# A change to a kernel

A Trainium2 kernel in Tile for eight cores. Each change is traced through the code before it is run; then its result is given, and at the end why.

## The inputs

From the reference program:

~~~python
kernel_name = 'mk_decoder_preln_d1_seqx_r2_84d666'
~~~

The reference program's inputs, by name, type and shape, before any split over the cores:

~~~text
x: bfloat16 [16, 100, 512]
ctx_1024: bfloat16 [16, 722, 512]
L0_attn_WQ: bfloat16 [512, 2048]
L0_attn_bQ: bfloat16 [2048]
L0_attn_WK: bfloat16 [512, 512]
L0_attn_bK: bfloat16 [512]
L0_attn_WV: bfloat16 [512, 2048]
L0_attn_bV: bfloat16 [2048]
L0_attn_WO: bfloat16 [512, 512]
L0_attn_bO: bfloat16 [512]
L0_attn_sink_scalars: bfloat16 [64]
L0_attn_v_nulls: bfloat16 [64, 32]
L0_xattn_Wq: bfloat16 [512, 512]
L0_xattn_bq: bfloat16 [512]
L0_xattn_Wk: bfloat16 [512, 512]
L0_xattn_bk: bfloat16 [512]
L0_xattn_Wv: bfloat16 [512, 512]
L0_xattn_bv: bfloat16 [512]
L0_xattn_Wo: bfloat16 [512, 512]
L0_xattn_bo: bfloat16 [512]
L0_ffn_w_freq_real: bfloat16 [512, 512]
L0_ffn_w_freq_imag: bfloat16 [512, 512]
L0_ffn_bias: bfloat16 [512]
~~~

## The kernel

This version passes the check below.

~~~python
import numpy as np
import ml_dtypes
import concourse.bass as bass
from concourse import mybir
F32 = mybir.dt.float32
BF = mybir.dt.bfloat16
ALU = mybir.AluOpType
ACTF = mybir.ActivationFunctionType
AX = mybir.AxisListType
T = 100
KV = 722
HK = 361
NB = 2
BIG = float(2**40)
NEG = -30000.0
SCALE = float(1.0 / np.sqrt(np.float32(32.0)))
def input_shard_spec():
    ax = ("core_a", "core_b", "hbm")
    return {"x": (ax, None, None), "ctx_1024": (ax, None, None)}
def _tables():
    bf = ml_dtypes.bfloat16
    t = {}
    p = np.arange(128)
    rm = np.zeros((128, 128), np.float32)
    for i in range(64):
        rm[2 * i + 1, 2 * i] = -1.0
        rm[2 * i, 2 * i + 1] = 1.0
    bones = (p[:, None] // 32 == p[None, :] // 32).astype(np.float32)
    d = p % 32
    inv = 1.0 / 10000.0 ** (2.0 * (d // 2) / 32.0)
    ang = np.arange(T)[None, :] * inv[:, None]
    eye = np.eye(128, dtype=np.float32)
    t["pa"] = np.concatenate([eye, -eye, rm, bones, np.cos(ang), np.sin(ang)], 1).astype(np.float32).astype(bf)
    q = np.arange(T)[:, None]
    k = np.arange(T)[None, :]
    dist = q - k
    masks = np.stack([(dist >= g) & (dist < h) for h, g in [(16, 0), (128, 16), (128, 0)]], 0)
    mb = np.where(masks, 0.0, NEG)
    zb = np.where((~masks).any(-1), 0.0, NEG)
    t["pb"] = np.concatenate(
        [
            mb.transpose(1, 0, 2).reshape(T, 300),
            mb.transpose(2, 0, 1).reshape(T, 300),
            (~masks).astype(np.float32).transpose(2, 0, 1).reshape(T, 300),
            np.repeat(zb.T[:, :, None], 16, 2).reshape(T, 48),
        ],
        1,
    ).astype(np.float32).astype(bf)
    sel = np.zeros((33, 10, T), np.float32)
    for r, row in enumerate((0, 1, 2, 3, 4, 32, 5, 6, 7, 8)):
        sel[row, r, :] = 4.0 if r == 3 else 1.0
    t["sel"] = sel.astype(bf)
    ne = np.zeros((33, 48, 101), np.float32)
    for h in range(48):
        ne[h % 16, h, :] = -1.0
    t["negE"] = ne.astype(bf)
    n = np.arange(512)
    w = 2 * np.pi * ((n[:, None] * n[None, :]) % 512) / 512.0
    co, si = np.cos(w), np.sin(w)
    def cut(ms, width):
        a = np.stack([m.reshape(4, 128, 512 // width, width) for m in ms], 0)
        return a.transpose(3, 2, 1, 0, 4).reshape(512 // width, 128, -1).astype(np.float32).astype(bf)
    t["fq"] = cut([co, si, -co], 128)
    t["fm"] = cut([co, si], 256)
    return t
def kernel(tc, ins, outs):
    nc = tc.nc
    out = outs[0]
    dram = {k: nc.inline_tensor(v, name="tb_" + k) for k, v in _tables().items()}
    with (
        tc.sbuf_pool(name="const", bufs=1) as cp,
        tc.sbuf_pool(name="work", bufs=2) as wp,
        tc.sbuf_pool(name="topk", bufs=3) as kp,
        tc.psum_pool(name="ps", bufs=1) as pp,
    ):
        lane = {"mode": 0, "n": 0}
        def b1(shape, dtype=F32, name="b1", tag="bx"):
            if lane["mode"] == 0:
                tag = ("b1", "bx")[lane["n"] % 2]
                lane["n"] += 1
            full = pp.tile([128, 512] if dtype == F32 else [128, 1024], dtype, name=name, tag=tag, bufs=2)
            n = int(np.prod(shape[1:]))
            v = full[0 : shape[0], 0:n]
            if len(shape) == 3:
                v = v.rearrange("p (a b) -> p a b", a=shape[1])
            elif len(shape) == 4:
                v = v.rearrange("p (a b c) -> p a b c", a=shape[1], b=shape[2])
            return v
        def b2(name, tag):
            return pp.tile([128, 2, 512], F32, name=name, tag=tag, bufs=1)
        nc.scalar.preload_act_table_set("natural_log_exp_and_others")
        pid = nc.sync.partition_id()
        x_sb = cp.tile([T, NB, 512], BF, name="x_sb")
        nc.sync.dma_start(out=x_sb[:, 0, :], in_=ins["x"][0])
        def load_const(k, eng):
            a = dram[k]
            tl = cp.tile(list(a.shape), BF, name="c_" + k)
            eng.dma_start(out=tl[:], in_=a[:])
            return tl
        def load_w(name, c0, c1, tag, eng, slot=None):
            tl = cp.tile([128, 4, c1 - c0], BF, name=tag, tag=slot or tag)
            eng.dma_start(out=tl[:], in_=ins[name][:, c0:c1].rearrange("(c p) o -> p c o", p=128))
            return tl
        def tload_w(name, tag):
            tl = cp.tile([128, 4, 512], BF, name=tag)
            nc.sync.dma_start_transpose(out=tl[:], in_=ins[name][:, :])
            return tl
        pa = load_const("pa", nc.sync)
        ident, nident, rot, bones = (pa[:, i * 128 : (i + 1) * 128] for i in range(4))
        cosT = pa[:, 512 : 512 + T]
        sinT = pa[:, 512 + T : 512 + 2 * T]
        wk = load_w("L0_attn_WK", 0, 512, "wk", nc.sync)
        wq = [load_w("L0_attn_WQ", 0, 512, "wq0", nc.sync)]
        pb = load_const("pb", nc.sync)
        wv = [load_w("L0_attn_WV", 0, 512, "wv0", nc.sync)]
        negE = load_const("negE", nc.sync)
        for i in (1, 2):
            wq.append(load_w("L0_attn_WQ", i * 512, (i + 1) * 512, f"wq{i}", nc.sync))
            wv.append(load_w("L0_attn_WV", i * 512, (i + 1) * 512, f"wv{i}", nc.sync))
        maskb = pb[:, 0:300].rearrange("p (a k) -> p a k", a=3)
        maskbT = pb[:, 300:600].rearrange("p (a k) -> p a k", a=3)
        nmaskT = pb[:, 600:900].rearrange("p (a k) -> p a k", a=3)
        zb = pb[:, 900:948]
        brow = cp.tile([33, 512], BF, name="brow")
        nc.gpsimd.memset(brow[:], 0.0)
        sel = load_const("sel", nc.scalar)
        def brows(r0, name, nr):
            nc.scalar.dma_start(out=brow[r0 : r0 + nr, :], in_=ins[name][0 : nr * 512].rearrange("(r o) -> r o", r=nr))
        brows(8, "L0_attn_bK", 1)
        brows(5, "L0_attn_bQ", 3)
        brows(0, "L0_attn_bV", 3)
        brows(3, "L0_attn_bO", 1)
        brows(4, "L0_ffn_bias", 1)
        rowt = cp.tile([24, 128], BF, name="rowt")
        def rows(r0, name, n0, n1):
            nr = (n1 - n0) // 128
            nc.gpsimd.dma_start(
                out=rowt[r0 : r0 + nr, :], in_=ins[name][n0:n1].rearrange("(r p) -> r p", p=128)
            )
        va = [cp.tile([101, 48, 33], BF, name=f"va{b}") for b in range(NB)]
        nc.gpsimd.memset(va[0][:, :, 32:33], 1.0)
        sinkrow = cp.tile([33, 48], BF, name="sinkrow")
        nc.gpsimd.dma_start(out=sinkrow[32:33, :], in_=ins["L0_attn_sink_scalars"][0:48][None, :])
        sinkb = cp.tile([T, 48], BF, name="sinkb")
        nc.gpsimd.dma_start(out=sinkb[:], in_=ins["L0_attn_sink_scalars"][0:48].partition_broadcast(T))
        kz = [[cp.tile([128, 4, T], BF, name=f"kz{b}{j}") for j in range(4)] for b in range(NB)]
        for j in range(4):
            nc.gpsimd.memset(kz[0][j][:], 0.0)
        nc.gpsimd.dma_start(out=va[0][100:101, :, 0:32], in_=ins["L0_attn_v_nulls"][0:48, :][None, :, :])
        rows(0, "L0_xattn_bq", 0, 512)
        rows(4, "L0_xattn_bk", 0, 512)
        rows(8, "L0_xattn_bv", 0, 512)
        rows(12, "L0_attn_bV", 1536, 2048)
        nc.gpsimd.dma_start(
            out=rowt[16:20, :],
            in_=ins["L0_attn_v_nulls"][48:64, :].rearrange("(r j) d -> r (j d)", j=4),
        )
        nc.gpsimd.dma_start(
            out=rowt[20:24, :].rearrange("r (j d) -> r j d", d=32),
            in_=ins["L0_attn_sink_scalars"][48:64].rearrange("(r j) -> r j", j=4)[:, :, None].to_broadcast([4, 4, 32]),
        )
        ctxT = [cp.tile([128, 4, 736], BF, name=f"ctxT{b}") for b in range(NB)]
        xwkT = tload_w("L0_xattn_Wk", "xwkT")
        nc.sync.dma_start_transpose(out=ctxT[0][:, :, 0:720], in_=ins["ctx_1024"][0][0:720, :])
        xwqT = tload_w("L0_xattn_Wq", "xwqT")
        wv.append(load_w("L0_attn_WV", 1536, 2048, "wv3", nc.sync))
        wo = load_w("L0_attn_WO", 0, 512, "wo", nc.sync)
        nc.sync.dma_start(out=x_sb[:, 1, :], in_=ins["x"][1])
        xwvT = tload_w("L0_xattn_Wv", "xwvT")
        nc.sync.dma_start_transpose(out=ctxT[1][:, :, 0:720], in_=ins["ctx_1024"][1][0:720, :])
        xwoT = tload_w("L0_xattn_Wo", "xwoT")
        ctail = cp.tile([2, NB, 512], BF, name="ctail")
        nc.gpsimd.dma_start(out=ctail[:], in_=ins["ctx_1024"][:, 720:722, :].rearrange("b k c -> k b c"))
        xbo = cp.tile([33, 512], BF, name="xbo")
        nc.gpsimd.dma_start(out=xbo[32:33, :], in_=ins["L0_xattn_bo"][:][None, :])
        nc.gpsimd.dma_start(out=va[1][100:101, :, 0:32], in_=ins["L0_attn_v_nulls"][0:48, :][None, :, :])
        for j in range(4):
            nc.gpsimd.memset(kz[1][j][:], 0.0)
        nc.gpsimd.memset(va[1][:, :, 32:33], 1.0)
        pcol = cp.tile([128, 24], F32, name="pcol")
        bqs = cp.tile([128, 4], F32, name="bqs")
        zt = cp.tile([T, 48], F32, name="zt")
        c3a = cp.tile([128, 4], F32, name="c3a")
        o3c = cp.tile([128, 4], F32, name="o3c")
        def do_tanh(dst, src, tmp):
            nc.scalar.activation(out=tmp, in_=src, func=ACTF.Exp, scale=2.0)
            nc.vector.tensor_scalar(out=tmp, in0=tmp, scalar1=1.0, scalar2=None, op0=ALU.add)
            nc.vector.reciprocal(tmp, tmp)
            nc.vector.tensor_scalar(out=dst, in0=tmp, scalar1=-2.0, scalar2=1.0, op0=ALU.mult, op1=ALU.add)
        def prep_sinks():
            th1 = cp.tile([T, 48], F32, name="th1")
            do_tanh(zt[:], sinkb[:], th1[:])
            nc.vector.tensor_tensor(out=zt[:], in0=zt[:], in1=zb, op=ALU.max)
            th2 = cp.tile([33, 48], F32, name="th2")
            do_tanh(negE[32:33, :, 100], sinkrow[32:33, :], th2[32:33, :])
        def prep_cols():
            pt = b1([128, 24], BF, "pcol_ps")
            nc.tensor.transpose(pt, rowt[:], ident[0:24, 0:24])
            nc.vector.tensor_copy(out=pcol[:], in_=pt)
            nc.vector.tensor_scalar(out=bqs[:], in0=pcol[:, 0:4], scalar1=SCALE, scalar2=None, op0=ALU.mult)
            ts3 = cp.tile([128, 4], F32, name="ts3")
            th3 = cp.tile([128, 4], F32, name="th3")
            do_tanh(ts3[:], pcol[:, 20:24], th3[:])
            mx3 = cp.tile([128, 4], F32, name="mx3")
            nc.vector.tensor_scalar(out=mx3[:], in0=ts3[:], scalar1=0.0, scalar2=None, op0=ALU.max)
            nc.scalar.activation(out=c3a[:], in_=mx3[:], func=ACTF.Exp, scale=-1.0)
            c3b = cp.tile([128, 4], F32, name="c3b")
            nc.vector.tensor_sub(c3b[:], ts3[:], mx3[:])
            nc.scalar.activation(out=c3b[:], in_=c3b[:], func=ACTF.Exp)
            z3 = cp.tile([128, 4], F32, name="z3")
            nc.vector.scalar_tensor_tensor(out=z3[:], in0=c3a[:], scalar=float(T), in1=c3b[:], op0=ALU.mult, op1=ALU.add)
            nc.vector.reciprocal(z3[:], z3[:])
            nc.vector.tensor_mul(c3a[:], c3a[:], z3[:])
            nc.vector.tensor_mul(c3b[:], c3b[:], z3[:])
            nc.vector.scalar_tensor_tensor(out=o3c[:], in0=pcol[:, 12:16], scalar=float(T), in1=c3a[:], op0=ALU.mult, op1=ALU.mult)
            nc.vector.tensor_mul(c3b[:], c3b[:], pcol[:, 16:20])
            nc.vector.tensor_add(o3c[:], o3c[:], c3b[:])
        def layernorm(src, dst, nm):
            st = wp.tile([T, 6], F32, name="st" + nm, tag="lnst")
            mv = wp.tile([T, 2], F32, name="mv" + nm, tag="lnmv")
            rs = wp.tile([T, 1], F32, name="rs" + nm, tag="lnrs")
            nc.vector.bn_stats(out=st[:], in_=src)
            nc.vector.bn_aggr(out=mv[:], in_=st[:])
            nc.vector.tensor_scalar(out=rs[:], in0=mv[:, 1:2], scalar1=1e-5, scalar2=None, op0=ALU.add)
            nc.scalar.activation(out=rs[:], in_=rs[:], func=ACTF.Ln)
            nc.scalar.activation(out=rs[:], in_=rs[:], func=ACTF.Exp, scale=-0.5)
            nc.vector.tensor_scalar(
                out=dst, in0=src, scalar1=mv[:, 0:1], scalar2=rs[:, 0:1], op0=ALU.subtract, op1=ALU.mult
            )
        def transpose4(src, dst, nm):
            ps = b1([128, 4, T], BF, "tp" + nm)
            for c in range(4):
                nc.tensor.transpose(ps[:, c, :], src[:, c * 128 : (c + 1) * 128], ident[0:T, 0:T])
            nc.vector.tensor_copy(out=dst, in_=ps)
        epsq = cp.tile([128, 1], F32, name="epsq")
        nc.vector.memset(epsq[:], float(np.finfo(np.float32).eps))
        onec = cp.tile([128, 1], BF, name="onec")
        nc.vector.memset(onec[:], 1.0)
        xT = [cp.tile([128, 4, T], BF, name=f"xT{b}") for b in range(NB)]
        qh = [cp.tile([128, 12, T], BF, name=f"qh{b}") for b in range(NB)]
        mxT = [[cp.tile([33, T], BF, name=f"mxT{b}{r}") for r in range(3)] for b in range(NB)]
        for b in range(NB):
            for r in range(3):
                nc.vector.memset(mxT[b][r][:], 0.0)
                nc.vector.memset(mxT[b][r][32:33, :], 1.0)
        x1 = [cp.tile([T, 512], F32, name=f"x1_{b}") for b in range(NB)]
        xs = [cp.tile([128, 4], BF, name=f"xs{b}") for b in range(NB)]
        obs = [[None] * 3 for b in range(NB)]
        def xprep(b):
            xn = wp.tile([T, 512], BF, name="xn", tag="xn")
            layernorm(x_sb[:, b, :], xn[:], f"a{b}")
            transpose4(xn, xT[b][:], f"a{b}")
            ps = b1([128, 4], F32, "xsps")
            for c in range(4):
                nc.tensor.matmul(ps[:, c : c + 1], lhsT=xn[:, c * 128 : (c + 1) * 128], rhs=onec[0:T, :], start=True, stop=True)
            nc.vector.tensor_copy(out=xs[b][:], in_=ps)
            yield
        pend = {}
        def qk_a(b, w, row, un):
            ps = b1([128, 4, T], F32, "qkps")
            for g in range(4):
                for c in range(4):
                    nc.tensor.matmul(
                        ps[:, g, :], lhsT=w[:, c, g * 128 : (g + 1) * 128], rhs=xT[b][:, c, :], start=(c == 0), stop=False
                    )
                nc.tensor.matmul(
                    ps[:, g, :], lhsT=brow[:, g * 128 : (g + 1) * 128], rhs=sel[:, row, :], start=False, stop=True
                )
            a = wp.tile([128, 4, T], BF, name="qka", tag="qka", bufs=3)
            nc.scalar.copy(out=a[:], in_=ps)
            sq = wp.tile([128, 4, T], BF, name="qksq", tag="qksq", bufs=3)
            nc.scalar.activation(out=sq[:], in_=ps, func=ACTF.Square)
            pend[b, un] = (a, sq)
            yield
        def qk_b(b, un):
            a, sq = pend.pop((b, un))
            rt = b1([128, 4, T], F32, "rt")
            nc.tensor.matmul(rt, lhsT=rot, rhs=a[:], start=True, stop=True)
            ss = b1([128, 4, T], F32, "ss")
            nc.tensor.matmul(ss, lhsT=bones, rhs=sq[:], start=True, stop=True)
            rs = wp.tile([128, 4, T], F32, name="qkrs", tag="qkrs", bufs=2)
            if un is None:
                nc.scalar.activation(out=rs[:], in_=ss, func=ACTF.Ln)
            else:
                nc.scalar.activation(out=rs[:], in_=ss, func=ACTF.Ln, scale=1.0 / 32.0, bias=epsq[:, 0:1])
            rsb = wp.tile([128, 4, T], BF, name="qkrsb", tag="qkrsb", bufs=2)
            nc.scalar.activation(out=rsb[:], in_=rs[:], func=ACTF.Exp, scale=-0.5)
            c4 = cosT[:, None, :].to_broadcast([128, 4, T])
            s4 = sinT[:, None, :].to_broadcast([128, 4, T])
            t1 = wp.tile([128, 4, T], BF, name="qkt1", tag="qkt1", bufs=2)
            nc.vector.tensor_tensor(out=t1[:], in0=a[:], in1=c4, op=ALU.mult)
            t2 = wp.tile([128, 4, T], BF, name="qkt2", tag="qkt2", bufs=2)
            nc.vector.tensor_tensor(out=t2[:], in0=rt, in1=s4, op=ALU.mult)
            nc.vector.tensor_tensor(out=t1[:], in0=t1[:], in1=t2[:], op=ALU.add)
            if un is None:
                for j in range(4):
                    sl = slice(32 * j, 32 * j + 32)
                    eng = nc.gpsimd if b else nc.vector
                    eng.tensor_tensor(out=kz[b][j][sl], in0=t1[sl], in1=rsb[sl], op=ALU.mult)
            else:
                nc.vector.tensor_tensor(out=qh[b][:, un : un + 4, :], in0=t1[:], in1=rsb[:], op=ALU.mult)
            yield
        def values(b, br):
            ps = b1([T, 512], F32, "vps")
            for c in range(4):
                nc.tensor.matmul(ps, lhsT=xT[b][:, c, :], rhs=wv[br][:, c, :], start=(c == 0), stop=False)
            nc.tensor.matmul(ps, lhsT=sel[:, br, :], rhs=brow[:], start=False, stop=True)
            nc.scalar.copy(
                out=va[b][0:T, br * 16 : (br + 1) * 16, 0:32], in_=ps.rearrange("p (h d) -> p h d", d=32)
            )
            yield
        o3 = [cp.tile([128, 4], F32, name=f"o3{b}") for b in range(NB)]
        def branch3(b):
            ps = b1([128, 4], F32, "v3ps")
            for g in range(4):
                for c in range(4):
                    nc.tensor.matmul(
                        ps[:, g : g + 1], lhsT=wv[3][:, c, g * 128 : (g + 1) * 128], rhs=xs[b][:, c : c + 1],
                        start=(c == 0), stop=(c == 3),
                    )
            nc.vector.tensor_tensor(out=o3[b][:], in0=ps, in1=c3a[:], op=ALU.mult)
            nc.vector.tensor_tensor(out=o3[b][:], in0=o3[b][:], in1=o3c[:], op=ALU.add)
            yield
        e0s = {}
        def attn_s(b, br, wide):
            mxa = wp.tile([T, 16], F32, name="mxa", tag="mxa", bufs=2)
            step = 2 if wide else 1
            for g0 in range(0, 4, step):
                if wide:
                    full = b2("sps", ("s1", "s2")[g0 // 2])
                    pss = [full[0:T, w, 0 : 4 * T].rearrange("p (j t) -> p j t", j=4) for w in range(2)]
                else:
                    pss = [b1([T, 4, T], F32, "sps")]
                for w, ps in enumerate(pss):
                    g = g0 + w
                    nc.tensor.matmul(
                        ps, lhsT=ident[0:T, 0:T], rhs=maskb[:, br : br + 1, :].to_broadcast([T, 4, T]),
                        start=True, stop=False,
                    )
                    for j in range(4):
                        nc.tensor.matmul(
                            ps[:, j, :], lhsT=qh[b][:, br * 4 + g, :], rhs=kz[b][j][:, g, :], start=False, stop=(j == 3)
                        )
                if wide:
                    nc.vector.tensor_reduce(
                        out=mxa[:, g0 * 4 : g0 * 4 + 8].rearrange("p (w j) -> p w j", w=2),
                        in_=full[0:T, :, 0 : 4 * T].rearrange("p w (j t) -> p w j t", j=4), axis=AX.X, op=ALU.max,
                    )
                else:
                    nc.vector.tensor_reduce(out=mxa[:, g0 * 4 : g0 * 4 + 4], in_=pss[0], axis=AX.X, op=ALU.max)
                yield
            mxb = wp.tile([T, 16], BF, name="mxb", tag="mxb")
            nc.vector.tensor_tensor(out=mxb[:], in0=mxa[:], in1=zt[:, br * 16 : br * 16 + 16], op=ALU.max)
            pst = b1([16, T], BF, "mxtps")
            nc.tensor.transpose(pst, mxb[:], ident[0:T, 0:T])
            nc.vector.tensor_copy(out=mxT[b][br][0:16, :], in_=pst)
            e0 = wp.tile([T, 16], F32, name="e0", tag="e0", bufs=3)
            nc.scalar.activation(out=e0[:], in_=mxb[:], func=ACTF.Exp, scale=-1.0)
            e0s[b, br] = e0
            yield
        def attn_o(b, br):
            e0 = e0s.pop((b, br))
            ob = wp.tile([T, 16, 32], BF, name=f"ob{br}", tag=f"ob{br}", bufs=1)
            obs[b][br] = ob
            pts = []
            def st(g):
                un = br * 4 + g
                ps = b1([101, 4, T], F32, "stps")
                for j in range(4):
                    nc.tensor.matmul(
                        ps[:, j, :], lhsT=negE[:, un * 4 + j, :], rhs=mxT[b][br][:], start=(j == 0), stop=False,
                        skip_group_check=True,
                    )
                nc.tensor.matmul(
                    ps[0:T], lhsT=ident[0:T, 0:T], rhs=maskbT[:, br : br + 1, :].to_broadcast([T, 4, T]),
                    start=False, stop=False, skip_group_check=True,
                )
                for j in range(4):
                    nc.tensor.matmul(
                        ps[0:T, j, :], lhsT=kz[b][j][:, g, :], rhs=qh[b][:, un, :], start=False, stop=(j == 3),
                        skip_group_check=True,
                    )
                pt_ = wp.tile([101, 4, T], BF, name="pT", tag="pT", bufs=4)
                nc.scalar.activation(out=pt_[:], in_=ps, func=ACTF.Exp)
                pts.append(pt_)
            def u(hf):
                h0 = br * 16 + hf * 8
                ups = b1([T, 8, 33], F32, "ups")
                nc.tensor.matmul(ups, lhsT=nmaskT[:, br, :], rhs=va[b][0:T, h0 : h0 + 8, :], start=True, stop=True)
                eu = wp.tile([T, 8, 33], BF, name="eu", tag="eu", bufs=2)
                nc.vector.tensor_tensor(
                    out=eu[:], in0=ups, in1=e0[:, hf * 8 : hf * 8 + 8, None].to_broadcast([T, 8, 33]), op=ALU.mult
                )
                return eu
            def o(hf, eu):
                h0 = br * 16 + hf * 8
                ops = b1([T, 8, 33], F32, "ops")
                nc.tensor.matmul(ops, lhsT=ident[0:T, 0:T], rhs=eu[:], start=True, stop=False)
                for h in range(8):
                    nc.tensor.matmul(
                        ops[:, h, :], lhsT=pts[hf * 2 + h // 4][:, h % 4, :], rhs=va[b][:, h0 + h, :], start=False,
                        stop=(h == 7),
                    )
                rz = wp.tile([T, 8], F32, name="rz", tag="rz")
                nc.vector.reciprocal(rz[:], ops[:, :, 32])
                nc.vector.tensor_tensor(
                    out=ob[:, hf * 8 : hf * 8 + 8, :], in0=ops[:, :, 0:32],
                    in1=rz[:, :, None].to_broadcast([T, 8, 32]), op=ALU.mult,
                )
            eu0 = u(0)
            st(0)
            yield
            st(1)
            yield
            eu1 = u(1)
            st(2)
            yield
            o(0, eu0)
            st(3)
            yield
            o(1, eu1)
            yield
        def attn_end(b):
            ot = b1([128, 4, T], F32, "otps")
            for g in range(4):
                for br in range(3):
                    nc.tensor.matmul(
                        ot[:, g, :], lhsT=obs[b][br][:].rearrange("p h d -> p (h d)")[:, g * 128 : (g + 1) * 128],
                        rhs=ident[0:T, 0:T], start=(br == 0), stop=(br == 2),
                    )
            oT = wp.tile([128, 4, T], BF, name="oT", tag="oT")
            nc.vector.tensor_tensor(
                out=oT[:], in0=ot, in1=o3[b][:, :, None].to_broadcast([128, 4, T]), op=ALU.add
            )
            ps = b1([T, 512], F32, "wops")
            nc.tensor.matmul(ps, lhsT=sel[:, 3, :], rhs=brow[:], start=True, stop=False)
            for c in range(4):
                nc.tensor.matmul(ps, lhsT=oT[:, c, :], rhs=wo[:, c, :], start=False, stop=(c == 3))
            nc.vector.scalar_tensor_tensor(
                out=x1[b][:], in0=ps, scalar=0.25, in1=x_sb[:, b, :], op0=ALU.mult, op1=ALU.add
            )
            yield
        def self_attn(b, wide):
            yield from xprep(b)
            yield from qk_a(b, wk, 9, None)
            yield from qk_a(b, wq[0], 6, 0)
            yield from qk_b(b, None)
            if b == 0:
                prep_sinks()
            yield from qk_a(b, wq[1], 7, 4)
            yield from qk_b(b, 0)
            yield from values(b, 0)
            yield from attn_s(b, 0, wide)
            yield from qk_a(b, wq[2], 8, 8)
            yield from qk_b(b, 4)
            yield from values(b, 1)
            yield from attn_s(b, 1, wide)
            yield from attn_o(b, 0)
            yield from qk_b(b, 8)
            yield from values(b, 2)
            yield from attn_s(b, 2, wide)
            yield from attn_o(b, 1)
            if b == 0:
                prep_cols()
                ctx_tail(0)
                for g in range(2):
                    ctx_k(0, g, ("s1", "s2")[g % 2])
            yield from branch3(b)
            yield from attn_o(b, 2)
            yield from attn_end(b)
        kT = [cp.tile([128, 4, KV], BF, name=f"kT{b}") for b in range(NB)]
        vx = [cp.tile([128, 6, 512], BF, name=f"vx{b}") for b in range(NB)]
        def ctx_tail(b):
            ps = b1([128, 4, 2], BF, "ctps")
            for c in range(4):
                nc.tensor.transpose(ps[:, c, :], ctail[0:2, b, c * 128 : (c + 1) * 128], ident[0:2, 0:2])
            nc.vector.tensor_copy(out=ctxT[b][:, :, 720:722], in_=ps)
        def ctx_k(b, g, tag):
            ps = b2("kps", tag)
            for hf in range(2):
                for c in range(4):
                    nc.tensor.matmul(
                        ps[:, hf, 0:HK], lhsT=xwkT[:, c, g * 128 : (g + 1) * 128],
                        rhs=ctxT[b][:, c, hf * HK : (hf + 1) * HK], start=(c == 0), stop=(c == 3),
                    )
            nc.scalar.activation(
                out=kT[b][:, g, :].rearrange("p (a k) -> p a k", a=2), in_=ps[:, :, 0:HK], func=ACTF.Identity,
                bias=pcol[:, 4 + g : 5 + g],
            )
        def ctx_v(b, m):
            n = min(128, KV - m * 128)
            ps = b1([n, 512], F32, "xvps")
            for c in range(4):
                nc.tensor.matmul(
                    ps, lhsT=ctxT[b][:, c, m * 128 : m * 128 + n], rhs=xwvT[:, c, :], start=(c == 0), stop=(c == 3)
                )
            nc.scalar.copy(out=vx[b][0:n, m, :], in_=ps)
        qz = [cp.tile([128, 4, 3, 4, 32], BF, name=f"qz{b}") for b in range(NB)]
        qr = cp.tile([128, 8 * 144], BF, name="qr")
        for b in range(NB):
            nc.gpsimd.memset(qz[b][:], 0.0)
        nc.gpsimd.memset(qr[:], 0.0)
        qrv = qr[:].rearrange("p (a n) -> p a n", n=144)
        def xq(b):
            xn = wp.tile([T, 512], BF, name="xn2", tag="xn")
            layernorm(x1[b][:], xn[:], f"b{b}")
            xnT = wp.tile([128, 4, T], BF, name="xnT", tag="xnT")
            transpose4(xn, xnT[:], f"b{b}")
            qt = wp.tile([128, 4, 4], BF, name="qt", tag="qt")
            for g in range(4):
                ps = b1([128, T], F32, "xqps")
                for c in range(4):
                    nc.tensor.matmul(
                        ps, lhsT=xwqT[:, c, g * 128 : (g + 1) * 128], rhs=xnT[:, c, :], start=(c == 0), stop=(c == 3)
                    )
                for j in range(4):
                    sl = slice(32 * j, 32 * j + 32)
                    src = ps[sl, 0:96].rearrange("p (i s) -> p i s", s=32)
                    if j % 2 or b:
                        nc.scalar.activation(
                            out=qz[b][sl, g, :, j, :], in_=src, func=ACTF.Identity, scale=SCALE, bias=bqs[sl, g : g + 1]
                        )
                    else:
                        nc.vector.tensor_scalar(
                            out=qz[b][sl, g, :, j, :], in0=src, scalar1=SCALE, scalar2=bqs[sl, g : g + 1],
                            op0=ALU.mult, op1=ALU.add,
                        )
                nc.vector.tensor_scalar(
                    out=qt[:, g, :], in0=ps[:, 96:100], scalar1=SCALE, scalar2=bqs[:, g : g + 1], op0=ALU.mult, op1=ALU.add
                )
            for j in range(4):
                sl = slice(32 * j, 32 * j + 32)
                nc.gpsimd.tensor_copy(out=qrv[sl, 4 * b : 4 * b + 4, 4 * j : 4 * j + 4], in_=qt[sl])
        es = [cp.tile([128, 768], BF, name=f"es{i}") for i in range(2)]
        for e in es:
            nc.gpsimd.memset(e[:, KV:768], 0.0)
        aoT = [cp.tile([128, 4, T], BF, name=f"aoT{b}") for b in range(NB)]
        cst = cp.tile([128, 2], F32, name="cst")
        nc.vector.memset(cst[:, 0:1], -1.0)
        nc.vector.memset(cst[:, 1:2], BIG)
        H2 = 181
        H3 = HK - H2
        WW = H2 + 24
        vio = cp.tile([128, 25, 3], F32, name="vio")
        def scores(ps, parts, more):
            for hf in range(2):
                for n, (lhs, kt) in enumerate(parts):
                    nc.tensor.matmul(
                        ps[:, hf, 0:HK], lhsT=lhs, rhs=kt[:, hf * HK : (hf + 1) * HK],
                        start=(n == 0), stop=(n == len(parts) - 1 and not more),
                    )
        def st_scores(t):
            s1 = b2("s1", "s1")
            scores(s1, t["parts"], False)
            s = kp.tile([128, 2, HK], F32, name="s", tag="s", bufs=4)
            nc.scalar.copy(out=s[:], in_=s1[:, :, 0:HK])
            t["s"] = s
        def st_fold(t):
            s = t["s"]
            hi = kp.tile([128, HK], F32, name="hi", tag="hi", bufs=2)
            nc.vector.tensor_tensor(out=hi[:], in0=s[:, 0, :], in1=s[:, 1, :], op=ALU.max)
            lo = kp.tile([128, HK], F32, name="lo", tag="lo", bufs=2)
            nc.gpsimd.tensor_tensor(out=lo[:], in0=s[:, 0, :], in1=hi[:], op=ALU.subtract)
            nc.gpsimd.tensor_tensor(out=lo[:], in0=lo[:], in1=s[:, 1, :], op=ALU.add)
            w = kp.tile([128, WW], F32, name="w", tag="w", bufs=3)
            nc.vector.tensor_tensor(out=w[:, 0:H3], in0=hi[:, 0:H3], in1=hi[:, H2:HK], op=ALU.max)
            nc.gpsimd.tensor_copy(out=w[:, H3:H2], in_=hi[:, H3:H2])
            lo2 = kp.tile([128, H3], F32, name="lo2", tag="lo2", bufs=2)
            if t["n"] % 2:
                nc.vector.tensor_tensor(out=lo2[:], in0=hi[:, 0:H3], in1=hi[:, H2:HK], op=ALU.min)
            else:
                nc.gpsimd.tensor_tensor(out=lo2[:], in0=hi[:, 0:H3], in1=w[:, 0:H3], op=ALU.subtract)
                nc.gpsimd.tensor_tensor(out=lo2[:], in0=lo2[:], in1=hi[:, H2:HK], op=ALU.add)
            t["w"], t["lo"], t["lo2"] = w, lo, lo2
        def st_top(t):
            w = t["w"]
            nc.vector.max(out=w[:, H2 : H2 + 8], in_=t["lo"][:])
            nc.vector.max(out=w[:, H2 + 8 : H2 + 16], in_=t["lo2"][:, 0 : H3 // 2])
            nc.vector.max(out=w[:, H2 + 16 : H2 + 24], in_=t["lo2"][:, H3 // 2 : H3])
            m8 = kp.tile([128, 32], F32, name="m8", tag="m8", bufs=2)
            v = kp.tile([128, WW], F32, name="v", tag="v", bufs=1)
            src = w
            for r in range(4):
                nc.vector.max(out=m8[:, 8 * r : 8 * r + 8], in_=src[:])
                if r < 3:
                    nc.vector.match_replace(
                        out=v[:], in_to_replace=m8[:, 8 * r : 8 * r + 8], in_values=src[:], imm_value=-3.0e38
                    )
                    src = v
            nc.gpsimd.tensor_tensor(
                out=vio[:, t["n"], :], in0=w[:, H2 + 7 : WW : 8], in1=m8[:, 31:32].to_broadcast([128, 3]), op=ALU.subtract
            )
            cut_bias(t, m8)
        def st_top_plain(t):
            s = t["s"][:].rearrange("p a k -> p (a k)")
            m8 = kp.tile([128, 32], F32, name="m8", tag="m8", bufs=2)
            v = cp.tile([128, KV], F32, name="vp", tag="wq0")
            src = s
            for r in range(4):
                nc.vector.max(out=m8[:, 8 * r : 8 * r + 8], in_=src)
                if r < 3:
                    nc.vector.match_replace(
                        out=v[:], in_to_replace=m8[:, 8 * r : 8 * r + 8], in_values=src, imm_value=-3.0e38
                    )
                    src = v[:]
            cut_bias(t, m8)
        def cut_bias(t, m8):
            bt = kp.tile([128, 4], F32, name="bt", tag="bt", bufs=4)
            nc.vector.tensor_tensor(out=bt[:, 0:2], in0=m8[:, 0:32:31], in1=cst[:], op=ALU.mult)
            nc.gpsimd.tensor_tensor(out=bt[:, 2:3], in0=bt[:, 0:1], in1=m8[:, 31:32], op=ALU.add)
            nc.gpsimd.tensor_scalar(
                out=bt[:, 3:4], in0=bt[:, 2:3], scalar1=BIG * 2.0**-22, scalar2=bt[:, 1:2], op0=ALU.mult, op1=ALU.add
            )
            t["bt"] = bt
        def st_exp(t):
            bt = t["bt"]
            r_ = kp.tile([128, 2, HK], BF, name="r", tag="r", bufs=2)
            nc.scalar.activation(out=r_[:], in_=t["s"][:], func=ACTF.Relu, scale=-BIG, bias=bt[:, 3:4])
            s2 = b2("s2", "s2")
            scores(s2, t["parts"], True)
            for hf in range(2):
                nc.tensor.matmul(s2[:, hf, 0:HK], lhsT=nident, rhs=r_[:, hf, :], start=False, stop=True)
            e = es[t["n"] % 2]
            z = kp.tile([128, 2], F32, name="z", tag="z", bufs=2)
            nc.scalar.activation(
                out=e[:, 0:KV].rearrange("p (a k) -> p a k", a=2), in_=s2[:, :, 0:HK], func=ACTF.Exp, bias=bt[:, 0:1],
                accum_out=z[:, 0:1],
            )
            nc.vector.reciprocal(z[:, 1:2], z[:, 0:1])
            dg = kp.tile([128, 128], BF, name="dg", tag="dg", bufs=2)
            nc.gpsimd.tensor_scalar(out=dg[:], in0=ident, scalar1=z[:, 1:2], scalar2=1.0, op0=ALU.mult, op1=ALU.mult)
            t["e"], t["dg"] = e, dg
        def st_pv(t):
            e, dg = t["e"], t["dg"]
            pT = kp.tile([128, 6, 128], BF, name="xpT", tag="xpT", bufs=2)
            for hf in range(2):
                ps = b1([128, 3, 128], F32, "ptps", "b1")
                for c in range(3):
                    cc = hf * 3 + c
                    nc.tensor.matmul(ps[:, c, :], lhsT=e[:, cc * 128 : (cc + 1) * 128], rhs=dg[:], start=True, stop=True)
                nc.scalar.copy(out=pT[:, 3 * hf : 3 * hf + 3, :], in_=ps)
            if t["kind"] is not None:
                b, g, i = t["kind"]
                oz = b1([128, 32], F32, "oz", "b1")
                for j in range(4):
                    sl = slice(32 * j, 32 * j + 32)
                    for c in range(6):
                        n = min(128, KV - c * 128)
                        nc.tensor.matmul(
                            oz[sl, :], lhsT=vx[b][0:n, c, (4 * g + j) * 32 : (4 * g + j + 1) * 32], rhs=pT[0:n, c, sl],
                            start=(c == 0), stop=(c == 5),
                        )
                nc.scalar.copy(out=aoT[b][:, g, 32 * i : 32 * i + 32], in_=oz)
                return
            o = b1([128, 8, 16], F32, "or", "b1")
            for a in range(8):
                b, g = a // 4, a % 4
                for c in range(6):
                    n = min(128, KV - c * 128)
                    nc.tensor.matmul(
                        o[:, a, :], lhsT=vx[b][0:n, c, g * 128 : (g + 1) * 128], rhs=pT[0:n, c, a * 16 : (a + 1) * 16],
                        start=(c == 0), stop=(c == 5),
                    )
            for j in range(4):
                sl = slice(32 * j, 32 * j + 32)
                for b in range(NB):
                    (nc.vector.tensor_copy if b else nc.scalar.copy)(
                        out=aoT[b][sl, :, 96:100], in_=o[sl, 4 * b : 4 * b + 4, 4 * j : 4 * j + 4]
                    )
        def ffn_q(part):
            ps = b1([128, 4, 128], F32, "fqps")
            pairs = [(ff["wfr"], 0), (ff["wfi"], 1)] if part == 0 else [(ff["wfr"], 1), (ff["wfi"], 2)]
            for m in range(4):
                n = 0
                for w, f in pairs:
                    for c in range(4):
                        nc.tensor.matmul(
                            ps[:, m, :], lhsT=w[:, c, m * 128 : (m + 1) * 128], rhs=ff["fq"][:, c, f, :],
                            start=(n == 0), stop=(n == 7),
                        )
                        n += 1
                yield
            nc.scalar.copy(out=ff["q"][:, part], in_=ps)
            yield
        def ffn_m():
            ps = b1([128, 256], F32, "fmps")
            n = 0
            for part in range(2):
                for c in range(4):
                    nc.tensor.matmul(
                        ps, lhsT=ff["q"][:, part, c, :], rhs=ff["fm"][:, c, part, :], start=(n == 0), stop=(n == 7)
                    )
                    n += 1
            ml = cp.tile([128, 256], BF, name="ml")
            nc.scalar.mul(out=ml[:], in_=ps, mul=1.0 / 512.0)
            mg = cp.tile([128, 8, 256], BF, name="mg", tag="wv2")
            with tc.collective(replica_groups=[list(range(8))], shared_outs=[mg[:]], sems=1) as cc:
                (recv,) = cc.sems
                cc.remote_dma_broadcast_einops(mg[:], ml[:], remote_sem=recv, repeat="R p f -> S p R f")
                cc.wait_inc(recv, 16, acquire=[mg[:]])
            ff["mf"] = mg[:].rearrange("p (c h) f -> p c (h f)", c=4)
        mine = [cp.tile([T, 512], BF, name=f"mine{b}") for b in range(NB)]
        def bias_row():
            bvc = cp.tile([128, 4], BF, name="bvc")
            nc.vector.tensor_copy(out=bvc[:], in_=pcol[:, 8:12])
            psf = b1([128, 512], F32, "brps")
            ps = psf[32:33, :]
            for c in range(4):
                nc.tensor.matmul(ps, lhsT=bvc[:, c : c + 1], rhs=xwoT[:, c, :], start=(c == 0), stop=(c == 3))
            nc.vector.tensor_tensor(out=brow[32:33, :], in0=ps, in1=xbo[32:33, :], op=ALU.add)
        def tail(b):
            ps = b1([T, 512], F32, "xops")
            nc.tensor.matmul(ps, lhsT=sel[:, 5, :], rhs=brow[:], start=True, stop=False)
            for c in range(4):
                nc.tensor.matmul(ps, lhsT=aoT[b][:, c, :], rhs=xwoT[:, c, :], start=False, stop=(c == 3))
            x2 = wp.tile([T, 512], F32, name="x2", tag="x2", bufs=1)
            nc.vector.tensor_tensor(out=x2[:], in0=ps, in1=x1[b][:], op=ALU.add)
            xn = wp.tile([T, 512], BF, name="xn3", tag="xn")
            layernorm(x2[:], xn[:], f"c{b}")
            xnT = wp.tile([128, 4, T], BF, name="xnT3", tag="xnT")
            transpose4(xn, xnT[:], f"c{b}")
            ps2 = b1([T, 512], F32, "ffps")
            nc.tensor.matmul(ps2, lhsT=sel[:, 4, :], rhs=brow[:], start=True, stop=False)
            for c in range(4):
                nc.tensor.matmul(ps2, lhsT=xnT[:, c, :], rhs=ff["mf"][:, c, :], start=False, stop=(c == 3))
            nc.vector.tensor_tensor(out=mine[b][:], in0=ps2, in1=x2[:], op=ALU.add)
        def gather(b):
            with tc.collective(replica_groups=[list(range(8))], shared_outs=[every[b][:]], sems=1) as cc:
                (recv,) = cc.sems
                cc.remote_dma_broadcast_einops(every[b][:], mine[b][:], remote_sem=recv, repeat="R p f -> S p R f")
                cc.wait_inc(recv, 16, acquire=[every[b][:]])
            nc.sync.dma_start(out=out[:, :, :].rearrange("(r b) t c -> b t r c", b=NB)[b], in_=every[b][:])
        def drain(*gens):
            for g_ in gens:
                for _ in g_:
                    pass
        drain(self_attn(0, True))
        xq(0)
        for g in range(2, 4):
            ctx_k(0, g, ("s1", "s2")[g % 2])
        lane["mode"] = 1
        ff = {}
        def ff_load():
            wfr = load_w("L0_ffn_w_freq_real", 0, 512, "wfr", nc.sync, "wk")
            wfi = load_w("L0_ffn_w_freq_imag", 0, 512, "wfi", nc.sync, "wq0")
            fq = cp.tile([128, 4, 3, 128], BF, name="fq", tag="wq1")
            nc.sync.dma_start(
                out=fq[:].rearrange("p a b c -> p (a b c)"),
                in_=dram["fq"][bass.ds(pid // 2, 1), :, :].rearrange("o p f -> p (o f)"),
            )
            fm = cp.tile([128, 4, 2, 256], BF, name="fm", tag="wq2")
            nc.sync.dma_start(
                out=fm[:].rearrange("p a b c -> p (a b c)"),
                in_=dram["fm"][bass.ds(pid % 2, 1), :, :].rearrange("o p f -> p (o f)"),
            )
            q = cp.tile([128, 2, 4, 128], BF, name="fqq", tag="wv0")
            ff.update(wfr=wfr, wfi=wfi, fq=fq, fm=fm, q=q)
            bias_row()
        def extras():
            for m in range(6):
                ctx_v(0, m)
                yield
            yield from self_attn(1, False)
            xq(1)
            yield
            ff_load()
            ctx_tail(1)
            for g in range(4):
                ctx_k(1, g, "s1")
                yield
            for m in range(6):
                ctx_v(1, m)
                yield
            yield from ffn_q(0)
            yield from ffn_q(1)
            ffn_m()
            yield
        tiles = [
            dict(kind=(b, g, i), parts=[(qz[b][:, g, i].rearrange("p j s -> p (j s)"), kT[b][:, g])])
            for b in range(NB) for g in range(4) for i in range(3)
        ]
        rest = dict(kind=None, parts=[(qr[:, a * 128 : (a + 1) * 128], kT[a // 4][:, a % 4]) for a in range(8)])
        tiles.insert(12, rest)
        for n, t in enumerate(tiles):
            t["n"] = n
        ex = extras()
        NT = len(tiles)
        for n in range(NT + 4):
            if n < NT:
                st_scores(tiles[n])
            if 0 <= n - 1 < NT:
                st_fold(tiles[n - 1])
            if 0 <= n - 3 < NT:
                st_exp(tiles[n - 3])
            if 0 <= n - 2 < NT:
                st_top(tiles[n - 2])
            if 0 <= n - 4 < NT:
                st_pv(tiles[n - 4])
            for _ in range(5 if n < 12 else 3):
                next(ex, None)
            if n == 19:
                drain(ex)
                every = [cp.tile([T, 8, 512], BF, name=f"every{b}", tag=("c_negE", "ctxT0")[b]) for b in range(NB)]
                tail(0)
        vm = cp.tile([128, 1], F32, name="vm")
        nc.vector.tensor_reduce(out=vm[:], in_=vio[:].rearrange("p n c -> p (n c)"), axis=AX.X, op=ALU.max)
        vb = cp.tile([128, 1], BF, name="vb")
        nc.vector.tensor_scalar(out=vb[:], in0=vm[:], scalar1=0.0, scalar2=None, op0=ALU.is_gt)
        vps = b1([1, 1], F32, "vps_")
        nc.tensor.matmul(vps, lhsT=vb[:], rhs=onec[:], start=True, stop=True)
        vi = cp.tile([1, 1], mybir.dt.int32, name="vi")
        nc.vector.tensor_copy(out=vi[:], in_=vps)
        flag = nc.values_load(vi[0:1, 0:1], min_val=0, max_val=128)
        with tc.If(flag > 0):
            for t in tiles:
                st_scores(t)
                st_top_plain(t)
                st_exp(t)
                st_pv(t)
            tail(0)
        gather(0)
        tail(1)
        gather(1)
~~~

## The check

Each version is built for the chip and then run in the instruction-level simulator with its race detector on. The run must end, and the outputs must be finite and agree with the reference within bounds. A version can fail by a data race, a semaphore race, a deadlock, NaN or inf, wrong values, a read of memory that it has not written, or a refusal by the build. The simulator fills memory that was never written with NaN and refuses most reads of bytes that still belong to an earlier tile. Tile gives a tile its slot at its first write; tiles of one tag take their slots in the order in which the code first writes them, while other ready work may be reordered; a deadlock over slots is found when the kernel is built. The race detector takes semaphore waits and drains, with what follows from them, as order. Queue order serves between TensorE's matmuls and transposes, except in the row-tile case below; on another engine it does not order a compute instruction's write after an earlier compute instruction's read, whatever the distance. It also counts as data races, when nothing orders them, two engines on one PSUM bank and 32-partition quadrant, reads included; two matmuls from different row tiles of one tiling mode into one bank and quadrant; and two Pool instructions in which different Q7 cores both read or both write the same 16 partitions, the cores being counted from each operand's start partition. A wait on an engine's compute instruction covers its earlier compute instructions. Most reads of SBUF or PSUM bytes last written under another tensor's name are refused, padding included.

## Change 1, to the kernel above

~~~diff
--- before.py
+++ after.py
@@ -105,7 +105,20 @@
             tl = cp.tile([128, 4, 512], BF, name=tag)
             nc.sync.dma_start_transpose(out=tl[:], in_=ins[name][:, :])
             return tl
+        brow = cp.tile([65, 512], BF, name="brow")
+        nc.vector.memset(brow[:], 0.0)
+        sel = cp.tile([65, 10, T], BF, name="c_sel")
+        nc.vector.memset(sel[32:64], 0.0)
+        nc.vector.memset(sel[64:65], 0.0)
+        negE = cp.tile([65, 48, 101], BF, name="c_negE")
+        nc.vector.memset(negE[32:64], 0.0)
+        def brows(r0, name, nr, eng):
+            eng.dma_start(out=brow[r0 : r0 + nr, :], in_=ins[name][0 : nr * 512].rearrange("(r o) -> r o", r=nr))
         pa = load_const("pa", nc.sync)
+        nc.sync.dma_start(out=sel[0:33], in_=dram["sel"][:])
+        brows(8, "L0_attn_bK", 1, nc.sync)
+        brows(5, "L0_attn_bQ", 3, nc.sync)
+        nc.sync.dma_start(out=x_sb[:, 1, :], in_=ins["x"][1])
         ident, nident, rot, bones = (pa[:, i * 128 : (i + 1) * 128] for i in range(4))
         cosT = pa[:, 512 : 512 + T]
         sinT = pa[:, 512 + T : 512 + 2 * T]
@@ -113,7 +126,8 @@
         wq = [load_w("L0_attn_WQ", 0, 512, "wq0", nc.sync)]
         pb = load_const("pb", nc.sync)
         wv = [load_w("L0_attn_WV", 0, 512, "wv0", nc.sync)]
-        negE = load_const("negE", nc.sync)
+        nc.sync.dma_start(out=negE[0:32], in_=dram["negE"][0:32])
+        nc.sync.dma_start(out=negE[64:65], in_=dram["negE"][32:33])
         for i in (1, 2):
             wq.append(load_w("L0_attn_WQ", i * 512, (i + 1) * 512, f"wq{i}", nc.sync))
             wv.append(load_w("L0_attn_WV", i * 512, (i + 1) * 512, f"wv{i}", nc.sync))
@@ -121,16 +135,9 @@
         maskbT = pb[:, 300:600].rearrange("p (a k) -> p a k", a=3)
         nmaskT = pb[:, 600:900].rearrange("p (a k) -> p a k", a=3)
         zb = pb[:, 900:948]
-        brow = cp.tile([33, 512], BF, name="brow")
-        nc.gpsimd.memset(brow[:], 0.0)
-        sel = load_const("sel", nc.scalar)
-        def brows(r0, name, nr):
-            nc.scalar.dma_start(out=brow[r0 : r0 + nr, :], in_=ins[name][0 : nr * 512].rearrange("(r o) -> r o", r=nr))
-        brows(8, "L0_attn_bK", 1)
-        brows(5, "L0_attn_bQ", 3)
-        brows(0, "L0_attn_bV", 3)
-        brows(3, "L0_attn_bO", 1)
-        brows(4, "L0_ffn_bias", 1)
+        brows(0, "L0_attn_bV", 3, nc.scalar)
+        brows(3, "L0_attn_bO", 1, nc.scalar)
+        brows(4, "L0_ffn_bias", 1, nc.scalar)
         rowt = cp.tile([24, 128], BF, name="rowt")
         def rows(r0, name, n0, n1):
             nr = (n1 - n0) // 128
@@ -139,8 +146,8 @@
             )
         va = [cp.tile([101, 48, 33], BF, name=f"va{b}") for b in range(NB)]
         nc.gpsimd.memset(va[0][:, :, 32:33], 1.0)
-        sinkrow = cp.tile([33, 48], BF, name="sinkrow")
-        nc.gpsimd.dma_start(out=sinkrow[32:33, :], in_=ins["L0_attn_sink_scalars"][0:48][None, :])
+        sinkrow = cp.tile([65, 48], BF, name="sinkrow")
+        nc.gpsimd.dma_start(out=sinkrow[64:65, :], in_=ins["L0_attn_sink_scalars"][0:48][None, :])
         sinkb = cp.tile([T, 48], BF, name="sinkb")
         nc.gpsimd.dma_start(out=sinkb[:], in_=ins["L0_attn_sink_scalars"][0:48].partition_broadcast(T))
         kz = [[cp.tile([128, 4, T], BF, name=f"kz{b}{j}") for j in range(4)] for b in range(NB)]
@@ -165,7 +172,6 @@
         xwqT = tload_w("L0_xattn_Wq", "xwqT")
         wv.append(load_w("L0_attn_WV", 1536, 2048, "wv3", nc.sync))
         wo = load_w("L0_attn_WO", 0, 512, "wo", nc.sync)
-        nc.sync.dma_start(out=x_sb[:, 1, :], in_=ins["x"][1])
         xwvT = tload_w("L0_xattn_Wv", "xwvT")
         nc.sync.dma_start_transpose(out=ctxT[1][:, :, 0:720], in_=ins["ctx_1024"][1][0:720, :])
         xwoT = tload_w("L0_xattn_Wo", "xwoT")
@@ -191,8 +197,8 @@
             th1 = cp.tile([T, 48], F32, name="th1")
             do_tanh(zt[:], sinkb[:], th1[:])
             nc.vector.tensor_tensor(out=zt[:], in0=zt[:], in1=zb, op=ALU.max)
-            th2 = cp.tile([33, 48], F32, name="th2")
-            do_tanh(negE[32:33, :, 100], sinkrow[32:33, :], th2[32:33, :])
+            th2 = cp.tile([65, 48], F32, name="th2")
+            do_tanh(negE[64:65, :, 100], sinkrow[64:65, :], th2[64:65, :])
         def prep_cols():
             pt = b1([128, 24], BF, "pcol_ps")
             nc.tensor.transpose(pt, rowt[:], ident[0:24, 0:24])
@@ -238,11 +244,11 @@
         nc.vector.memset(onec[:], 1.0)
         xT = [cp.tile([128, 4, T], BF, name=f"xT{b}") for b in range(NB)]
         qh = [cp.tile([128, 12, T], BF, name=f"qh{b}") for b in range(NB)]
-        mxT = [[cp.tile([33, T], BF, name=f"mxT{b}{r}") for r in range(3)] for b in range(NB)]
+        mxT = [[cp.tile([65, T], BF, name=f"mxT{b}{r}") for r in range(3)] for b in range(NB)]
         for b in range(NB):
             for r in range(3):
-                nc.vector.memset(mxT[b][r][:], 0.0)
-                nc.vector.memset(mxT[b][r][32:33, :], 1.0)
+                nc.gpsimd.memset(mxT[b][r][:], 0.0)
+                nc.gpsimd.memset(mxT[b][r][64:65, :], 1.0)
         x1 = [cp.tile([T, 512], F32, name=f"x1_{b}") for b in range(NB)]
         xs = [cp.tile([128, 4], BF, name=f"xs{b}") for b in range(NB)]
         obs = [[None] * 3 for b in range(NB)]
@@ -441,25 +447,24 @@
             )
             yield
         def self_attn(b, wide):
-            yield from xprep(b)
             yield from qk_a(b, wk, 9, None)
             yield from qk_a(b, wq[0], 6, 0)
             yield from qk_b(b, None)
+            yield from qk_b(b, 0)
+            yield from qk_a(b, wq[1], 7, 4)
+            yield from values(b, 0)
             if b == 0:
                 prep_sinks()
-            yield from qk_a(b, wq[1], 7, 4)
-            yield from qk_b(b, 0)
-            yield from values(b, 0)
             yield from attn_s(b, 0, wide)
+            yield from qk_b(b, 4)
+            yield from attn_s(b, 1, wide)
             yield from qk_a(b, wq[2], 8, 8)
-            yield from qk_b(b, 4)
+            yield from attn_o(b, 0)
             yield from values(b, 1)
-            yield from attn_s(b, 1, wide)
-            yield from attn_o(b, 0)
             yield from qk_b(b, 8)
-            yield from values(b, 2)
             yield from attn_s(b, 2, wide)
             yield from attn_o(b, 1)
+            yield from values(b, 2)
             if b == 0:
                 prep_cols()
                 ctx_tail(0)
@@ -476,17 +481,26 @@
                 nc.tensor.transpose(ps[:, c, :], ctail[0:2, b, c * 128 : (c + 1) * 128], ident[0:2, 0:2])
             nc.vector.tensor_copy(out=ctxT[b][:, :, 720:722], in_=ps)
         def ctx_k(b, g, tag):
-            ps = b2("kps", tag)
+            if tag is None:
+                pss = [b1([128, HK], F32, "kps") for hf in range(2)]
+            else:
+                full = b2("kps", tag)
+                pss = [full[:, hf, 0:HK] for hf in range(2)]
             for hf in range(2):
                 for c in range(4):
                     nc.tensor.matmul(
-                        ps[:, hf, 0:HK], lhsT=xwkT[:, c, g * 128 : (g + 1) * 128],
+                        pss[hf], lhsT=xwkT[:, c, g * 128 : (g + 1) * 128],
                         rhs=ctxT[b][:, c, hf * HK : (hf + 1) * HK], start=(c == 0), stop=(c == 3),
                     )
-            nc.scalar.activation(
-                out=kT[b][:, g, :].rearrange("p (a k) -> p a k", a=2), in_=ps[:, :, 0:HK], func=ACTF.Identity,
-                bias=pcol[:, 4 + g : 5 + g],
-            )
+                if tag is None:
+                    nc.scalar.activation(
+                        out=kT[b][:, g, hf * HK : (hf + 1) * HK], in_=pss[hf], func=ACTF.Identity, bias=pcol[:, 4 + g : 5 + g]
+                    )
+            if tag is not None:
+                nc.scalar.activation(
+                    out=kT[b][:, g, :].rearrange("p (a k) -> p a k", a=2), in_=full[:, :, 0:HK], func=ACTF.Identity,
+                    bias=pcol[:, 4 + g : 5 + g],
+                )
         def ctx_v(b, m):
             n = min(128, KV - m * 128)
             ps = b1([n, 512], F32, "xvps")
@@ -734,7 +748,7 @@
             for g_ in gens:
                 for _ in g_:
                     pass
-        drain(self_attn(0, True))
+        drain(xprep(0), xprep(1), self_attn(0, True))
         xq(0)
         for g in range(2, 4):
             ctx_k(0, g, ("s1", "s2")[g % 2])
@@ -761,16 +775,16 @@
                 ctx_v(0, m)
                 yield
             yield from self_attn(1, False)
-            xq(1)
-            yield
-            ff_load()
             ctx_tail(1)
             for g in range(4):
-                ctx_k(1, g, "s1")
+                ctx_k(1, g, None)
                 yield
+            xq(1)
+            yield
             for m in range(6):
                 ctx_v(1, m)
                 yield
+            ff_load()
             yield from ffn_q(0)
             yield from ffn_q(1)
             ffn_m()
@@ -780,7 +794,7 @@
             for b in range(NB) for g in range(4) for i in range(3)
         ]
         rest = dict(kind=None, parts=[(qr[:, a * 128 : (a + 1) * 128], kT[a // 4][:, a % 4]) for a in range(8)])
-        tiles.insert(12, rest)
+        tiles.insert(16, rest)
         for n, t in enumerate(tiles):
             t["n"] = n
         ex = extras()
@@ -796,10 +810,11 @@
                 st_top(tiles[n - 2])
             if 0 <= n - 4 < NT:
                 st_pv(tiles[n - 4])
-            for _ in range(5 if n < 12 else 3):
+            for _ in range(7 if n < 12 else 3):
                 next(ex, None)
             if n == 19:
                 drain(ex)
+            if n == 21:
                 every = [cp.tile([T, 8, 512], BF, name=f"every{b}", tag=("c_negE", "ctxT0")[b]) for b in range(NB)]
                 tail(0)
         vm = cp.tile([128, 1], F32, name="vm")
~~~

### Trace

1. The hunks in order.
   - `brow`, `sel`, `negE` become 65-row tiles. They get vector memsets, and `brows` takes an engine.
   - Sync now loads `sel[0:33]`, brow rows 8 and 5..7, and `x_sb[:,1]` early.
   - `negE` arrives in two DMAs (0:32, and row 32 into 64).
   - The old `brow`, `sel` and Pool memset go away.
   - `sinkrow`, `th2` and the `do_tanh` row move from 32 to 64.
   - `mxT` has 65 rows, memset on Pool.
   - `self_attn` is reordered and `xprep` is hoisted.
   - `ctx_k` gains a `tag None` path on the `bx` banks.
   - `extras` is reordered, `ff_load` later.
   - `rest` moves to index 16, there are 7 extras per trip, and `tail(0)` moves to n == 21.

2. Are all 65 rows of each operand written?
   - `brow[:]` is zeroed whole, then rows 0..8 get biases; row 32 comes from `bias_row`.
   - `sel`: memsets cover 32..63 and 64, the DMA covers 0..32. Row 32 is written twice, zero then table, an overlap that Tile orders as write after write.
   - `negE`: DMA 0..31, memset 32..63, DMA 64.
   - `mxT`: memset whole.
   - No row of a K=65 matmul holds NaN.

3. Does the arithmetic survive the move to row 64? Table rows 0..15 of `negE` hold -1 over all 101 columns, so output rows get -max. Row 64 receives the table's row 32, all zero, and `do_tanh(negE[64:65, :, 100], ...)` then fills column 100, which meets `nc.gpsimd.memset(mxT[b][r][64:65, :], 1.0)`. Row 100 of the result is tanh(sink) - max, as before. For `sel`, index 5 still selects partition 32, and `bias_row` still writes `brow[32:33, :]`. Rows 33..64 contribute zero times zero.

4. Start partitions and operand legality: memsets start at 0, 32 (32 rows) and 64 (1 row). `th2[64:65]`, `sinkrow[64:65]` and `negE[64:65]` share one quadrant. K=65 with M=128, 100 or 101 fits the array, and each matmul's two operands both start at partition 0. Bytes per partition are unchanged, since only row counts grew.

5. The Pool memsets of `mxT`: the first starts at 0, so partition 64 falls to core 4; the second starts at 64, so the same partition falls to core 0. Different cores write the same 16 partitions in adjacent Pool instructions. Does anything order them? The Trainium skill says of the GPSIMD engine that consecutive Pool instructions are no barrier between cores and that a wait on the producer's semaphore is needed. Both instructions are written under Tile, outside any critical section, and name the same tile with overlapping bytes. Tile records write-after-write on tile access history and emits the waits itself when the required tick has not been observed. The pair is therefore an edge with a semaphore, provided that Tile does not drop it as same-engine order. The same kind of edge is needed by the untouched `qr` memset followed by `nc.gpsimd.tensor_copy(out=qrv[sl, ...])` at start 32, where core 0 rewrites what core 2 zeroed. In the printed lines nothing between those two makes another engine wait on the `qr` memset, so that pair too rests on Tile's own wait. This remains the riskiest access.

6. Is `mxT` ordered against other engines? The DVE copy `out=mxT[b][br][0:16, :]` overlaps the full memset, so it waits on Pool. TensorE reads all 65 rows and depends on both memsets and the copy.

7. `self_attn` order, for each b: qk_a(None), qk_a(0), qk_b(None), qk_b(0), qk_a(4), values 0, attn_s 0, qk_b(4), attn_s 1, qk_a(8), attn_o 0, values 1, qk_b(8), attn_s 2, attn_o 1, values 2, branch3, attn_o 2. Every `pend.pop` follows its store. attn_s 0 reads qh 0..3 (from un=0), attn_s 1 reads 4..7, attn_s 2 reads 8..11. attn_o r follows values r. `prep_sinks` precedes the first reader of `zt` and the first `st`. `prep_cols` precedes `branch3(0)`. At most two `e0` live against bufs=3, and `qka` likewise.

8. `drain(xprep(0), xprep(1), self_attn(0, True))` writes `xT[1]` and `xs[1]` before `self_attn(1)`. `x_sb[:,1]` is loaded earlier in the code. Tag `xn` has two slots, and each xn is released after its transposes and `xsps` matmuls.

9. `ctx_k(1, g, None)` calls two b1 tiles on `bx` before writing either. The slot is taken at first write: four matmuls and the activation for hf 0, then hf 1. With two slots, neither fill waits on something written after it. 361 F32 fit in 512, and the two halves 0:361 and 361:722 cover `kT`. `ctx_tail(1)` comes first, so columns 720..721 are present.

10. Do the extras come in time?
    - ctx_v(0): 6 steps.
    - self_attn(1, False): 6 + 5 + 1 + 5 + 1 + 5 + 1 + 1 + 5 + 5 + 1 + 1 + 5 + 1 = 43, total 49.
    - ctx_k: 53; xq(1): 54; ctx_v(1): 60; the two ffn_q: 70; ffn_m: 71.
    - Twelve trips of 7 give 84, and step 54 falls in trip n=7.
    - Tile 12, the first of b=1, is scored at n=12 and finds `qz[1]` and `kT[1]` written. `vx[1]` is complete in trip 8, before st_pv of tile 12 at n=16.

11. `rest` at 16 is scored at n=16 with `kT[1]` and `qr` complete, and its st_pv runs at n=20. The b=0 tiles end their st_pv at n=15. `tail(0)` at n=21 therefore finds `aoT[0]` columns 0..95 and 96..99 written. At the old n == 19 this would not hold, but that line moved too. Indices 0..24 still fill all 25 `vio` columns.

12. Reused tags: `wk`, `wq0`, `wq1`, `wq2`, `wv0`, `wv2` are last read in self_attn(1), step 49, before `ff_load` in step 61. `every[0]` takes `c_negE`, named the same by the new tile; 8192 bytes against 9696. `every[1]` takes `ctxT0`, last read by ctx_v(0). `bias_row` inside `ff_load` still precedes `tail(0)`.

13. PSUM row tiles: K=65 contributions accumulate with K=128 ones in one bank, both in full-height tiles from row 0. Other engines meet the banks through the same tile tracking. Sync DMAs wait only on the early DVE memsets, which wait on nothing, so no cycle forms.

14. Weighing: rows, order and trip counts close. The riskiest access is the Pool pair on `mxT` partition 64, closed by Tile's write-after-write edge on the same tile. The forecast is a pass, with a data race there as the main alternative.

Verdict before the run: it passes the check (chance of passing: 77 in 100).

### Result

The version passed the check.

## Why change 1 passed

A near version read memory that it had not written, or went out of bounds:

~~~text
concourse.bass_interp.WorkerFailure: Worker process crashed during simulation: 1 (exit code 1), 2 (exit code 1), 3 (exit code 1), 4 (exit code 1), 5 (exit code 1), 6 (exit code 1), 7 (exit code 1), 8 (exit code 1)
Worker 1 raised RuntimeError: Attempt to read data for sbuf tensor aoT0_249 (id: 74) accessed memory that's partially uninitialized
(The other workers' errors are in this exception's `raised`, and on stderr.)
~~~

From that version to this one:

~~~diff
--- before.py
+++ after.py
@@ -106,5 +106,18 @@
             nc.sync.dma_start_transpose(out=tl[:], in_=ins[name][:, :])
             return tl
+        brow = cp.tile([65, 512], BF, name="brow")
+        nc.vector.memset(brow[:], 0.0)
+        sel = cp.tile([65, 10, T], BF, name="c_sel")
+        nc.vector.memset(sel[32:64], 0.0)
+        nc.vector.memset(sel[64:65], 0.0)
+        negE = cp.tile([65, 48, 101], BF, name="c_negE")
+        nc.vector.memset(negE[32:64], 0.0)
+        def brows(r0, name, nr, eng):
+            eng.dma_start(out=brow[r0 : r0 + nr, :], in_=ins[name][0 : nr * 512].rearrange("(r o) -> r o", r=nr))
         pa = load_const("pa", nc.sync)
+        nc.sync.dma_start(out=sel[0:33], in_=dram["sel"][:])
+        brows(8, "L0_attn_bK", 1, nc.sync)
+        brows(5, "L0_attn_bQ", 3, nc.sync)
+        nc.sync.dma_start(out=x_sb[:, 1, :], in_=ins["x"][1])
         ident, nident, rot, bones = (pa[:, i * 128 : (i + 1) * 128] for i in range(4))
         cosT = pa[:, 512 : 512 + T]
@@ -114,6 +127,4 @@
         pb = load_const("pb", nc.sync)
         wv = [load_w("L0_attn_WV", 0, 512, "wv0", nc.sync)]
-        negE = cp.tile([65, 48, 101], BF, name="c_negE")
-        nc.gpsimd.memset(negE[32:64], 0.0)
         nc.sync.dma_start(out=negE[0:32], in_=dram["negE"][0:32])
         nc.sync.dma_start(out=negE[64:65], in_=dram["negE"][32:33])
@@ -125,17 +136,7 @@
         nmaskT = pb[:, 600:900].rearrange("p (a k) -> p a k", a=3)
         zb = pb[:, 900:948]
-        brow = cp.tile([65, 512], BF, name="brow")
-        nc.gpsimd.memset(brow[:], 0.0)
-        sel = cp.tile([65, 10, T], BF, name="c_sel")
-        nc.gpsimd.memset(sel[32:64], 0.0)
-        nc.gpsimd.memset(sel[64:65], 0.0)
-        nc.scalar.dma_start(out=sel[0:33], in_=dram["sel"][:])
-        def brows(r0, name, nr):
-            nc.scalar.dma_start(out=brow[r0 : r0 + nr, :], in_=ins[name][0 : nr * 512].rearrange("(r o) -> r o", r=nr))
-        brows(8, "L0_attn_bK", 1)
-        brows(5, "L0_attn_bQ", 3)
-        brows(0, "L0_attn_bV", 3)
-        brows(3, "L0_attn_bO", 1)
-        brows(4, "L0_ffn_bias", 1)
+        brows(0, "L0_attn_bV", 3, nc.scalar)
+        brows(3, "L0_attn_bO", 1, nc.scalar)
+        brows(4, "L0_ffn_bias", 1, nc.scalar)
         rowt = cp.tile([24, 128], BF, name="rowt")
         def rows(r0, name, n0, n1):
@@ -172,5 +173,4 @@
         wv.append(load_w("L0_attn_WV", 1536, 2048, "wv3", nc.sync))
         wo = load_w("L0_attn_WO", 0, 512, "wo", nc.sync)
-        nc.sync.dma_start(out=x_sb[:, 1, :], in_=ins["x"][1])
         xwvT = tload_w("L0_xattn_Wv", "xwvT")
         nc.sync.dma_start_transpose(out=ctxT[1][:, :, 0:720], in_=ins["ctx_1024"][1][0:720, :])
@@ -248,6 +248,6 @@
         for b in range(NB):
             for r in range(3):
-                nc.vector.memset(mxT[b][r][:], 0.0)
-                nc.vector.memset(mxT[b][r][64:65, :], 1.0)
+                nc.gpsimd.memset(mxT[b][r][:], 0.0)
+                nc.gpsimd.memset(mxT[b][r][64:65, :], 1.0)
         x1 = [cp.tile([T, 512], F32, name=f"x1_{b}") for b in range(NB)]
         xs = [cp.tile([128, 4], BF, name=f"xs{b}") for b in range(NB)]
@@ -448,18 +448,17 @@
             yield
         def self_attn(b, wide):
-            yield from xprep(b)
             yield from qk_a(b, wk, 9, None)
             yield from qk_a(b, wq[0], 6, 0)
             yield from qk_b(b, None)
             yield from qk_b(b, 0)
+            yield from qk_a(b, wq[1], 7, 4)
+            yield from values(b, 0)
             if b == 0:
                 prep_sinks()
             yield from attn_s(b, 0, wide)
-            yield from qk_a(b, wq[1], 7, 4)
-            yield from values(b, 0)
             yield from qk_b(b, 4)
             yield from attn_s(b, 1, wide)
+            yield from qk_a(b, wq[2], 8, 8)
             yield from attn_o(b, 0)
-            yield from qk_a(b, wq[2], 8, 8)
             yield from values(b, 1)
             yield from qk_b(b, 8)
@@ -750,5 +749,5 @@
                 for _ in g_:
                     pass
-        drain(self_attn(0, True))
+        drain(xprep(0), xprep(1), self_attn(0, True))
         xq(0)
         for g in range(2, 4):
@@ -816,4 +815,5 @@
             if n == 19:
                 drain(ex)
+            if n == 21:
                 every = [cp.tile([T, 8, 512], BF, name=f"every{b}", tag=("c_negE", "ctxT0")[b]) for b in range(NB)]
                 tail(0)
~~~

The place most likely to break is `tail(0)`, whose matmuls read all 100 columns of `aoT[b]`. Columns 0..95 come from the b=0 tiles' `st_pv`; columns 96..99 come only from `rest`, copied out by `out=aoT[b][sl, :, 96:100]`. With `tiles.insert(16, rest)`, `rest` has index 16 and its `st_pv` runs on trip n == 20. The added `if n == 21:` puts `tail(0)` after it. Tile takes dependencies from the order in which the code writes the instructions, so a read written before its producer waits for nothing.

The near version lacks that line, so `tail(0)` runs under `if n == 19`, one trip before `rest` is evacuated. Its message, a partly uninitialised read of `aoT0_249`, fits columns 96..99 of `aoT[0]`; it names the tile, not the columns. The rule comes from the code's order and the message. The kernel before the change also had `tail(0)` at n == 19, protected by `tiles.insert(12, rest)`, which put that `st_pv` at n == 16.

The new Pool memsets of `mxT` start at 0 and 64, so cores 4 and 0 both write partition 64. That hazard is real on trn2; the wait Tile derives from the overlapping writes separates the two memsets of one tile, and the detector reported nothing. Chip: not run.

The trace in hindsight. Step 11 decided it: `rest` scored at n=16, its `st_pv` at n=20, `tail(0)` at n=21, with the remark that the old n == 19 would fail. The near version's run shows exactly that.

Step 10 says "ffn_m: 71". Each `ffn_q` yields five times, so 60 becomes 70 and `ffn_m` is 71: correct.

Step 12 says "self_attn(1), step 49, before `ff_load` in step 61": the order is right, though 49 is the step where `self_attn(1)` ends; the last of those reads is in `values(1, 2)`, step 42.

Step 5 rested on Tile not dropping a same-engine edge, a guess about the builder; the pass settles that doubt for the simulator.

Step 13's "Sync DMAs wait only on the early DVE memsets" is too wide: the Sync DMAs in `ff_load` also wait for the last readers of the slots they reuse. Those readers are written earlier, so the conclusion stands.

To carry over. When a work item is moved later in a software-pipelined loop, recompute the trip of its last stage and check that every consumer placed by a fixed trip number is written after it.
